# Layer-normed attention block followed by a routed mixture of expert MLPs

A Trainium2 kernel in raw Bass, and a series of changes to it. Each change is traced through the code, then its result is given.

The kernel normalises 128-token chunks, transposes them on the tensor engine, and keeps many float32 operands as a high and a low F16 part so that matmuls retain precision. Attention runs in pipelined units: scores and row maxima, exponentials on the scalar engine, value products in PSUM, then the output projection added into `acc`. The router forms the parts of one key per token in `bank[5]`; `expert_ids` and `ranks` turn the keys into an expert and a row `pos`, by which GpSimd scatters tokens to `xsort` and gathers results from `ysort`. The expert loop works on sorted 128-row tiles with weights that were split earlier and stored in `wsplit`. Five engine programs run in one block, and counting semaphores such as `act_cast`, `dve_ws`, `pool_const` and `dve_rt` order every hand-over between them.

## The inputs

The reference program's inputs, by name, type and shape:

~~~text
L0_attn_x: float32 [32, 256, 128]
L0_attn_Wq: float32 [256, 128]
L0_attn_Wkv_down: float32 [64, 128]
L0_attn_Wk_up: float32 [256, 64]
L0_attn_Wv_up: float32 [256, 64]
L0_attn_Wo: float32 [128, 256]
L0_ffn_wr: float32 [128]
L0_ffn_br: float32 []
L0_ffn_W1: float32 [8, 128, 512]
L0_ffn_b1: float32 [8, 512]
L0_ffn_W2: float32 [8, 512, 128]
L0_ffn_b2: float32 [8, 128]
~~~

## The kernel

This version passes the check below. Parts that the changes do not touch are left out, as marked.

~~~python
from contextlib import ExitStack
import concourse.bass as bass
from concourse import mybir
P = 128
F32 = mybir.dt.float32
F16 = mybir.dt.float16
I32 = mybir.dt.int32
ALU = mybir.AluOpType
ACT = mybir.ActivationFunctionType
AX = mybir.AxisListType
WS = 16.0
EPS = 1e-5
def attention_moe_block(nc, x, wqT, wkvd, wkupT, wvupT, woT, wr, br, W1, b1T, W2, b2, out):
    B, T, D = x.shape
    HD = 32
    NH = wqT.shape[1] // HD
    R = wkvd.shape[0]
    E, _, F = W1.shape
    NTOK = B * T
    NC = NTOK // P
    SB = 4 * P
    NSB = NTOK // SB
    HG = 4
    NG = NH // HG
    NU = NSB * NG
    UPI = 4
    NIT = NU // UPI
    LEAD = 13
    WSTEP = (4, 6, 8, 9, 11, 12, 14, 15)
    FC = F // P
    NT = NC + E
    NB = 7
    W1E = 2 * F + 8
    WE = W1E + 2 * F
    SCALE = float(HD) ** -0.5
# ... lines 36 to 39 left out
    xsort = nc.dram_tensor("xsort", (NT * P, D), F32).ap()
    ysort = nc.dram_tensor("ysort", (NT * P, D), F32).ap()
    wsplit = nc.dram_tensor("wsplit", (E, P, WE // 2), F32).ap()
    with ExitStack() as ctx:
        def sb(name, shape, dt):
            return ctx.enter_context(nc.sbuf_tensor(name, shape, dt))
        def sem(name):
            return ctx.enter_context(nc.semaphore(name))
# ... lines 48 to 55 left out
        padd = sb("padd", [P, 2, HG, T], F32)
        split = sb("split", [P, 2, 4, SB], F16)
        vt = sb("vt", [P, 2, 4, NH * HD], F32)
        oTh = sb("oTh", [P, 2, NG, SB], F16)
        oTl = sb("oTl", [P, 2, NG, SB], F16)
        lnl = sb("lnl", [P, T], F32)
        rinv = sb("rinv", [P, 2, T], F32)
        on = sb("on", [P, 2, T], F32)
        negm = sb("negm", [P, 2, P], F16)
        mT = sb("mT", [P, P], F16)
        wq_s = sb("wq_s", [D, 2, NH * HD], F16)
        wk_s = sb("wk_s", [D, 2, NH * HD], F16)
        wv_s = sb("wv_s", [D, 2, NH * HD], F16)
        wo_s = sb("wo_s", [P, 2, NG, D], F16)
        ident = sb("ident", [P, P], F32)
        ident16 = sb("ident16", [P, P], F16)
        ones = sb("ones", [P, P], F32)
        zrow = sb("zrow", [P, D], F32)
        wr_s = sb("wr_s", [D, 4], F16)
        sel = sb("sel", [P, E, P], F16)
        b1c = sb("b1c", [P, E * FC], F32)
        route = sb("route", [P, 184], F32)
        b2s = sb("b2s", [P, D], F16)
        pos = sb("pos", [P, NC], I32)
        texp = sb("texp", [P, 88], I32)
        stk_f = stk[:, :, :, :, :].rearrange("p a b c d -> p (a b c d)")
        prob_f = prob[:, :, :, :, :].rearrange("p a b c d -> p (a b c d)")
        padd_f = padd[:, :, :, :].rearrange("p a b c -> p (a b c)")
        wraw = stk_f[:, 12288:16384].bitcast(F32)
        wstage = [wraw[:, 0:1024], wraw[:, 1024:2048], prob_f[:, 0:1024], prob_f[:, 2560:3584]]
        wout = stk_f[:, 8192:12288].rearrange("p (a n) -> p a n", a=2)
        wout_f = stk_f[:, 8192:12288].bitcast(F32).rearrange("p (a n) -> p a n", a=2)
        wblk = wout.rearrange("p a (b s n) -> p a b s n", b=8, s=2)
        wq_f, wkup_f, wvup_f = prob_f[:, 1024:1280], prob_f[0:R, 1280:1536], prob_f[0:R, 1536:1792]
        wkvd_f, wo_f = prob_f[0:R, 1792:1920], prob_f[:, 1920:2176]
        wr_f, br_f = prob_f[:, 2176:2177], prob_f[:, 2304:2305]
        wr_i, wr_c, wr_d = prob_f[:, 2180:2181].bitcast(I32), prob_f[:, 2181:2182], prob_f[:, 2182:2183]
        b2_f = prob_f[:, 2432:2432 + D]
        stats = padd_f[:, 0:NC * 6].rearrange("p (c s) -> p c s", s=6)
        lnb = padd_f[:, 384:384 + NC * 6].rearrange("p (s c) -> p s c", c=NC)
        ones16 = padd_f[0:16, 768:768 + SB // 2].bitcast(F16)
        keys, kf, kgt, ef = (padd_f[:, 1024 + 64 * i:1088 + 64 * i] for i in range(4))
        ki = padd_f[:, 1280:1344].bitcast(I32)
        iota_ti = padd_f[:, 1472:1560].bitcast(I32)
        earlier = padd_f[:, 1736:1864]
        oTh_f = oTh[:, :, :, :].rearrange("p a b c -> p (a b c)").bitcast(F32)
        oTl_f = oTl[:, :, :, :].rearrange("p a b c -> p (a b c)").bitcast(F32)
        oh = oTh_f[:, 512:1024].rearrange("p (e c) -> p e c", e=E)
        cum = oTl_f[:, 512:1024].rearrange("p (e c) -> p e c", e=E)
        place = on[:, :, :].rearrange("p a t -> p (a t)")
        ct_e, iota_t, tsum = route[:, 0:8], route[:, 8:96], route[:, 96:184]
        n_e, nt_e, off_e, iota_e = (route[:, 96 + 8 * i:104 + 8 * i] for i in range(4))
        nt_i = route[:, 128:136].bitcast(I32)
        iota_ei = route[:, 136:144].bitcast(I32)
        upto = route[:, 144:144 + E + 1]
        posf = route[:, 96:160]
        cmp = xTh[:, 0:1408].bitcast(F32).rearrange("p (t e) -> p t e", e=E)
        xs = xTh[:, 0:2048].bitcast(F32).rearrange("p (a n) -> p a n", a=8)
        ys = xTh[:, 2048:4096].bitcast(F32).rearrange("p (a n) -> p a n", a=8)
        h32 = xTl[:, 0:2048].bitcast(F32).rearrange("p (a n) -> p a n", a=2)
        fTh = xTl[:, 2048:2560].rearrange("p (a n) -> p a n", a=4)
        fTl = xTl[:, 2560:3072].rearrange("p (a n) -> p a n", a=4)
        hh = split[:, 0, :, :]
        hl = split[:, 1, :, :]
        w2 = wf[:, 0:E * 2 * F]
        w1 = wf[:, E * 2 * F:E * 2 * F + NB * W1E].rearrange("p (a n) -> p a n", a=NB)
        w1_f = wf32[:, E * F:E * F + NB * W1E // 2].rearrange("p (a n) -> p a n", a=NB)
        yg = wf[:, 0:2048].bitcast(F32).rearrange("p (a c n) -> p a c n", a=2, c=4)
        psum = ctx.enter_context(nc.psum_tensor("psum", [P, 8, 512], F32))
        bank = [psum[:, i, :] for i in range(8)]
        sp_small = sem("sp_small")
        sp_x0 = [sem(f"sp_x0_{i}") for i in range(4)]
        sp_x = [sem(f"sp_x{i}") for i in range(4)]
# ... lines 129 to 199 left out
        def experts_of(first, count, engine):
            return nc.values_load_multi_w_load_instructions(
                texp[0:1, first + 2:first + 2 + count], engines=[engine], min_val=0, max_val=E - 1,
                skip_runtime_bounds_check_because="a count of 0 to 8 experts, limited to 7 on the chip")[1]
        block = ctx.enter_context(nc.Block())
        def unit_of(it, k):
            return it * UPI + k
        @block.sync
        def _(sp):
            def rows_of(dram, chunk, n):
                return dram[chunk * P:(chunk + n) * P, :].rearrange("(b p i) d -> p b i d", p=P, i=2)
            def acc_of(chunk, n):
                return acc[:, chunk:chunk + n, :].rearrange("p (b i) d -> p b i d", i=2)
            for s in range(4):
                sp.dma_start(acc_of(4 * s, 4), rows_of(x_rows, 4 * s, 4)).then_inc(sp_x0[s], 16)
            for dst, src in ((wq_f, wqT), (wkvd_f, wkvd), (wkup_f, wkupT), (wvup_f, wvupT),
                             (wo_f, woT), (b1c[:], b1T),
                             (b2_f[0:E], b2), (b2_f[32:32 + E], b2),
                             (wr_f, wr.rearrange("(p o) -> p o", o=1)), (br_f, br.partition_broadcast(P))):
                sp.dma_start(dst, src).then_inc(sp_small, 16)
            for q in range(1, 4):
                sp.dma_start(acc_of(q * NC // 4, NC // 4), rows_of(x_rows, q * NC // 4, NC // 4)).then_inc(sp_x[q], 16)
            def load_weights(e):
                sp.dma_start(wstage[e % 4][:, 0:F], W1[e]).then_inc(sp_w[e % 4], 16)
                sp.dma_start(wstage[e % 4][:, F:2 * F].rearrange("p (c d) -> p c d", c=FC),
                             W2[e].rearrange("(c p) d -> p c d", p=P)).then_inc(sp_w[e % 4], 16)
            def store_weights(e):
                sp.wait_ge(pool_lo, e + 1)
                sp.dma_start(wsplit[e, :, 0:F], wout_f[:, e % 2, 0:F]).then_inc(sp_ws[e % 2], 16)
                sp.dma_start(wsplit[e, :, W1E // 2:], wout_f[:, e % 2, F:2 * F]).then_inc(sp_ws[e % 2], 16)
            def store_zeros(i):
                rows = xsort[9 * P * i:9 * P * (i + 1), :].rearrange("(c p) d -> p c d", p=P)
                sp.dma_start(rows, zrow[:].unsqueeze(1).broadcast_to([P, 9, D])).then_inc(sp_zero, 16)
            def load_max(w, k):
                sp.wait_ge(act_mT, w + 1)
                sp.dma_start(stk[96:97, k % 4, 1, :, :], mT[0:16, :]).then_inc(sp_mrow, 16)
            def load_stack(v, k):
                def part(row, side, src):
                    sp.dma_start(stk[row:row + 32, k % 4, side, :, :], split[:, k % 2, src, :]
                                 ).then_inc(sp_stk[k % 4], 16)
# ... lines 240 to 249 left out
            def store_out(s, chunk, row):
                sp.wait_ge(dve_out, s + 1)
                sp.dma_start(out_rows[bass.ds(row, SB), :].rearrange("(b p i) d -> p b i d", p=P, i=2),
                             acc[:, bass.ds(chunk, 4), :].rearrange("p (b i) d -> p b i d", i=2)).then_inc(sp_out, 16)
            def load_w2(e, par, rounds):
                column = e * F if isinstance(e, int) else sp.snap(e * F)
                sp.wait_ge(pool_scat[par], 128 * rounds)
                sp.dma_start(wf32[:, bass.ds(column, F)], wsplit[bass.ds(e, 1), :, W1E // 2:].squeeze(0)
                             ).then_inc(sp_wf, 16)
# ... lines 259 to 281 left out
            def load_group(g):
                sp.dma_start(xs[:, 4 * (g % 2):4 * (g % 2) + 4, :],
                             xsort[4 * P * g:4 * P * (g + 1), :].rearrange("(c p) d -> p c d", p=P)
                             ).then_inc(sp_ld[g % 2], 16)
            def store_group(g):
                sp.wait_ge(dve_y, 4 * g + 4)
                sp.dma_start(ysort[4 * P * g:4 * P * (g + 1), :].rearrange("(c p) d -> p c d", p=P),
                             ys[:, 4 * (g % 2):4 * (g % 2) + 4, :]).then_inc(sp_st[g % 2], 16)
            def load_w1(t, e):
                if t >= NB:
                    sp.wait_ge(act_h32, t - NB + 1)
                sp.dma_start(w1_f[:, t % NB, :], wsplit[bass.ds(e, 1), :, 0:W1E // 2].squeeze(0)).then_inc(sp_w1[t % NB], 16)
            def experts():
# ... lines 295 to 300 left out
                load_w2(E - 1, 1, NIT // 2)
                sp.wait_ge(dve_rt, 3)
                for t0 in range(0, NT, 8):
                    ex = experts_of(t0, 8, mybir.EngineType.SP)
# ... lines 305 to 316 left out
            load_stack(1, 1)
            sp.wait_ge(act_cast, 3)
            sp.dma_start(wsplit[:, :, F:W1E // 2].rearrange("e p c -> p e c"),
                         b1c[:].rearrange("p (e c) -> p e c", e=E)).then_inc(sp_b1, 16)
            for e in range(E):
                if e == 6:
                    sp.wait_ge(pool_const, 8)
                    for j in range(2):
                        sp.dma_start(stk[96:97, j, 0, :, :], ones16[4 * j:4 * j + 4, :]).then_inc(sp_ones[0], 16)
# ... lines 326 to 347 left out
        def _(pool):
            c = [0]
            def step(ins):
                c[0] += 1
                ins.then_inc(pool_const, 1)
                pool.wait_ge(pool_const, c[0])
            step(nc.gpsimd.memset(ident[:], 0.0))
            step(nc.gpsimd.affine_select(out=ident[:], in_=ident[:], compare_op=ALU.not_equal, fill=1.0,
                                         base=0, pattern=[[-1, P]], channel_multiplier=1))
            step(nc.gpsimd.tensor_copy(ident16[:], ident[:]))
            step(nc.gpsimd.memset(ones[:], 1.0))
            step(nc.gpsimd.memset(ones16, 1.0))
            step(nc.gpsimd.memset(zrow[:], 0.0))
            step(nc.gpsimd.memset(earlier, 0.0))
            step(nc.gpsimd.affine_select(out=earlier, in_=earlier, compare_op=ALU.is_gt, fill=-1.0,
                                         base=0, pattern=[[1, P]], channel_multiplier=-1))
            step(nc.gpsimd.iota(iota_ei, pattern=[[1, E]], base=0, channel_multiplier=0))
            step(nc.gpsimd.iota(iota_ti, pattern=[[1, 88]], base=-2, channel_multiplier=0))
            step(nc.gpsimd.tensor_copy(iota_e, iota_ei))
            step(nc.gpsimd.tensor_copy(iota_t, iota_ti))
            pool.wait_ge(sp_small, 16 * 10)
            step(nc.gpsimd.tensor_copy(wr_i, wr_f))
            step(nc.gpsimd.tensor_copy(wr_c, wr_i))
            step(nc.gpsimd.tensor_scalar(wr_s[:, 0:1], wr_c, WS, None, ALU.mult))
            step(nc.gpsimd.tensor_tensor(wr_d, wr_f, wr_c, ALU.subtract))
            step(nc.gpsimd.tensor_scalar(wr_d, wr_d, WS, None, ALU.mult))
            step(nc.gpsimd.tensor_copy(wr_s[:, 1:2], wr_d))
            step(nc.gpsimd.tensor_tensor(wr_s[:, 2:3], wr_d, wr_s[:, 1:2], ALU.subtract))
            def norm(s):
                pool.wait_ge(dve_ln, s // 4 + 1)
                for ch in (4 * s + 2, 4 * s + 3):
                    ins = nc.gpsimd.tensor_scalar(xn_all[:, ch, :], acc[:, ch, :], lnb[:, 3, ch:ch + 1],
                                                  lnb[:, 4, ch:ch + 1], ALU.mult, ALU.add)
                ins.then_inc(pool_xn, 1)
            def weights_low(e):
                pool.wait_ge(act_w, e + 1)
                nc.gpsimd.tensor_tensor(
                    wblk[:, e % 2, :, 1, :], wstage[e % 4].rearrange("p (b n) -> p b n", b=8),
                    wblk[:, e % 2, :, 0, :], ALU.subtract).then_inc(pool_lo, 1)
            for s in range(NSB):
                norm(s)
                if s in WSTEP:
                    weights_low(WSTEP.index(s))
            for e in range(len(WSTEP), E):
                weights_low(e)
            step(nc.gpsimd.memset(sel[:], 0.0))
            for base in (0, -32):
                step(nc.gpsimd.affine_select(out=sel[:], in_=sel[:], compare_op=ALU.not_equal, fill=WS,
                                             base=base, pattern=[[-1, E], [0, P]], channel_multiplier=1))
            def hidden_low(t, k):
                pool.wait_ge(dve_hh, t + 1)
                nc.gpsimd.tensor_tensor(hl[:, k, :], h32[:, k % 2, :], hh[:, k, :], ALU.subtract).then_inc(pool_hl, 1)
            def hidden_lows():
                with pool.Fori(0, NT // 4) as it:
                    for k in range(4):
                        hidden_low(it * 4 + k, k)
            def scatter(j):
                g = j // 8
                if j % 8 == 0 and g >= 2:
                    pool.wait_ge(pool_scat[g % 2], 128 * (g // 2))
                nc.gpsimd.indirect_dma_start(
                    out=xsort, out_offset=bass.IndirectOffsetOnAxis(ap=pos[:, j:j + 1], axis=0),
                    in_=xn_all[:, j, :], in_offset=None).then_inc(pool_scat[g % 2], 16)
            def gather(s, i):
                if s >= 2 and i == 0:
                    pool.wait_ge(dve_out, s - 1)
                j = 4 * s + i
                nc.gpsimd.indirect_dma_start(
                    out=yg[:, s % 2, i, :], out_offset=None, in_=ysort,
                    in_offset=bass.IndirectOffsetOnAxis(ap=pos[:, j:j + 1], axis=0)
                ).then_inc(pool_g[s % 2], 16)
            for u in range(NU):
                if u == 2:
                    pool.wait_ge(dve_rt, 2)
                    pool.wait_ge(sp_zero, 16 * 8)
                if u == NU // 2:
                    hidden_lows()
                    for par in range(2):
                        pool.wait_ge(sp_st[par], 16 * NT // 8)
                done = 0
                for n in range(8):
                    bb, h = n // 4, n % 4
                    if u < NU - 2 and n in (1, 3, 5, 6):
                        pool.wait_ge(act_exp, 8 * u + n + 1)
                        if h == 1 and u > 0:
                            pool.wait_ge(pe_pv, 2 * (u - 1) + bb + 1)
                        hs = slice(h - n % 2, h + 1)
                        nc.gpsimd.tensor_tensor(padd[:, bb, hs], prob[:, bb, hs, 0, :], prob[:, bb, hs, 1, :],
# ... lines 436 to 444 left out
        def _(act):
            n = [0]
            def cast(dst, src, scale):
                n[0] += 1
                nc.scalar.activation(dst, src, ACT.Copy, scale=scale).then_inc(act_cast, 1)
            def norm(s):
                for ch in (4 * s, 4 * s + 1):
                    ins = nc.scalar.activation(xn_all[:, ch, :], acc[:, ch, :], ACT.Identity,
                                               scale=lnb[:, 3, ch:ch + 1], bias=lnb[:, 4, ch:ch + 1])
                ins.then_inc(act_xn, 1)
            def evac(s):
                act.wait_ge(pe_xT, s + 1)
                nc.scalar.activation(xTh[:, s * SB:(s + 1) * SB], bank[2 + s % 3], ACT.Copy).then_inc(act_xTh, 1)
            def expert_weights(e):
                act.wait_ge(sp_w[e % 4], 32 * (e // 4 + 1))
                if e >= 2:
                    act.wait_ge(sp_ws[e % 2], 32 * (e // 2))
                nc.scalar.activation(wblk[:, e % 2, :, 0, :], wstage[e % 4].rearrange("p (b n) -> p b n", b=8),
                                     ACT.Copy, scale=WS)
                nc.scalar.activation(wstage[e % 4], wstage[e % 4], ACT.Copy, scale=WS).then_inc(act_w, 1)
            def q_high(v, k, b=6):
                act.wait_ge(pe_q, v + 1)
                nc.scalar.activation(split[:, k % 2, 1, :], bank[b], ACT.Copy,
                                     scale=1.0 / WS).then_inc(act_qh, 1)
            def k_high(v, k, b=7):
                act.wait_ge(pe_k, v + 1)
                if not isinstance(v, int) or v >= 2:
                    j = (k + 2) % 4
                    act.wait_ge(sp_stk[j], (v - 2 - j) * 24 + 96)
                nc.scalar.activation(split[:, k % 2, 2, :], bank[b], ACT.Copy,
                                     scale=1.0 / WS).then_inc(act_kh, 1)
            def root(q):
                cols = slice(q * NC // 4, (q + 1) * NC // 4)
                act.wait_ge(dve_var, q + 1)
                nc.scalar.activation(lnb[:, 2, cols], lnb[:, 1, cols], ACT.Sqrt).then_inc(act_sd, 1)
            def v_copy(v, k):
                act.wait_ge(pe_v, v + 1)
                if not isinstance(v, int) or v >= 4:
                    act.wait_ge(pe_pv, v * 2 - 4 - 2 * (k % 2))
                nc.scalar.activation(vt[:, (k // 2) % 2, 2 * (k % 2):2 * (k % 2) + 2, :].rearrange("p a c -> p (a c)"),
                                     bank[6], ACT.Copy, scale=1.0 / WS).then_inc(act_v, 1)
            def exp(u, n, first):
                act.wait_ge(pe_st, 8 * u + n + 1)
                bb, h = n // 4, n % 4
                if h == 0 and not first:
                    act.wait_ge(pe_pv, 2 * (u - 1) + bb + 1)
                nc.scalar.activation(prob[:, bb, h, :, :].rearrange("p a c -> p (a c)"), bank[2 + n % 2],
                                     ACT.Exp, scale=SCALE).then_inc(act_exp, 1)
# ... lines 493 to 501 left out
            def o_high(b, k, bb, s):
                act.wait_ge(dve_on, b + 1)
                if k % 2 == 0 and (not isinstance(s, int) or s >= 2):
                    act.wait_ge(pe_wo, s - 1)
                nc.scalar.activation(oTh[:, (k // 2) % 2, k % 2, bb * T:(bb + 1) * T], on[:, bb, :],
                                     ACT.Copy).then_inc(act_oh, 1)
            def max_T(w, b=4):
                act.wait_ge(pe_mT, w + 1)
                if not isinstance(w, int) or w > 0:
                    act.wait_ge(sp_mrow, 16 * w)
                nc.scalar.activation(mT[0:16, :], bank[b][:, 0:64].bitcast(F16)[0:16, :],
                                     ACT.Copy).then_inc(act_mT, 1)
# ... lines 514 to 544 left out
            def hidden_out(t):
                act.wait_ge(pe_h, t + 1)
                if t >= 2:
                    act.wait_ge(pool_hl, t - 1)
                b1 = w1_f[:, t % NB, F:F + FC]
                for fc in range(FC):
                    f = slice(fc * P, (fc + 1) * P)
                    ins = nc.scalar.activation(h32[:, t % 2, f], bank[4 + (t + 2) % 4][:, f], ACT.Relu,
                                               bias=b1[:, fc:fc + 1])
                ins.then_inc(act_h32, 1)
            root(0)
            for s in range(NSB):
                act.wait_ge(dve_ln, s // 4 + 1)
                norm(s)
                if s == 0:
                    act.wait_ge(sp_small, 16 * 10)
                    act.wait_ge(dve_set, 1)
                    cast(wq_s[:, 0, :], wq_f, WS)
                    cast(wo_s[:, 0, :, :].rearrange("p g d -> p (g d)"), wo_f, WS)
                    cast(b1c[:], b1c[:], WS)
                    cast(b2s[0:E, :], b2_f[0:E, :], WS)
                    cast(b2s[32:32 + E, :], b2_f[32:32 + E, :], WS)
                    act.wait_ge(pe_fold, 1)
                    cast(wk_s[:, 0, :], bank[6][:, 0:256], WS)
                    cast(wv_s[:, 0, :], bank[6][:, 256:512], WS)
                evac(s)
                if s == 1:
                    k_high(0, 0)
                    q_high(0, 0)
                if s == 2:
                    k_high(1, 1)
                    q_high(1, 1)
                if s == 4:
                    v_copy(0, 0)
                    k_high(2, 2)
# ... lines 580 to 605 left out
        def _(dve):
            V = nc.vector
# ... lines 608 to 611 left out
            c = [0]
            def step(ins):
                c[0] += 1
                ins.then_inc(dve_keys, 1)
                dve.wait_ge(dve_keys, c[0])
            def statistics(s):
                if s < 4:
                    dve.wait_ge(sp_x0[s], 16)
                else:
                    dve.wait_ge(sp_x[s // 4], 16)
                for ch in range(4 * s, 4 * s + 4):
                    V.bn_stats(stats[:, ch:ch + 1, :], acc[:, ch:ch + 1, :]).then_inc(dve_stat, 1)
            def variance(q):
                ch = slice(q * NC // 4, (q + 1) * NC // 4)
                dve.wait_ge(dve_stat, (q + 1) * NC // 4)
                me, m2e, mo, m2o = (stats[:, ch, i] for i in (1, 2, 4, 5))
                V.tensor_tensor(lnb[:, 5, ch], me, mo, ALU.add).then_inc(dve_stat2, 1)
# ... lines 629 to 634 left out
                V.scalar_tensor_tensor(lnb[:, 1, ch], lnb[:, 2, ch], 1.0 / D, lnb[:, 1, ch],
                                       ALU.mult, ALU.add).then_inc(dve_var, 1)
            def scale_bias(q):
                ch = slice(q * NC // 4, (q + 1) * NC // 4)
                dve.wait_ge(act_sd, q + 1)
                step(V.reciprocal(lnb[:, 3, ch], lnb[:, 2, ch]))
                dve.wait_ge(dve_var, q + 1)
                V.scalar_tensor_tensor(lnb[:, 4, ch], lnb[:, 0, ch], -1.0, lnb[:, 3, ch],
                                       ALU.mult, ALU.mult).then_inc(dve_ln, 1)
                dve.wait_ge(dve_ln, q + 1)
            def low_T(s):
                dve.wait_ge(act_xTh, s + 1)
                cols = slice(s * SB, (s + 1) * SB)
                V.tensor_tensor(xTl[:, cols], bank[2 + s % 3], xTh[:, cols], ALU.subtract).then_inc(dve_xTl, 1)
            def low_part(v, k, done, high, idx_h, idx_l, b):
                dve.wait_ge(high, v + 1)
                V.scalar_tensor_tensor(split[:, k % 2, idx_l, :], bank[b], 1.0 / WS,
                                       split[:, k % 2, idx_h, :], ALU.mult, ALU.subtract
                                       ).then_inc(done, 1)
            def q_low(v, k, b=6):
                low_part(v, k, dve_ql, act_qh, 1, 3, b)
            def k_low(v, k, b=7):
                low_part(v, k, dve_kl, act_kh, 2, 0, b)
            def low(dst, src, high, scale):
                V.scalar_tensor_tensor(dst, src, scale, high, ALU.mult, ALU.subtract).then_inc(dve_ws, 1)
            def weight_lows():
                dve.wait_ge(act_cast, 5)
                low(wq_s[:, 1, :], wq_f, wq_s[:, 0, :], WS)
                low(wo_s[:, 1, :, :].rearrange("p g d -> p (g d)"), wo_f,
                    wo_s[:, 0, :, :].rearrange("p g d -> p (g d)"), WS)
                low(b2s[32:32 + E, :], b2_f[32:32 + E, :], b2s[32:32 + E, :], WS)
                dve.wait_ge(act_cast, 7)
                low(wk_s[:, 1, :], bank[6][:, 0:256], wk_s[:, 0, :], WS)
                low(wv_s[:, 1, :], bank[6][:, 256:512], wv_s[:, 0, :], WS)
            def expert_ids():
                dve.wait_ge(pool_const, 12)
                dve.wait_ge(pe_key, NSB)
                step(V.reduce_sum(keys, bank[5][:, 0:6 * NC].rearrange("p (c s) -> p c s", s=6), AX.X))
                step(V.tensor_scalar(keys, keys, 1.0 / WS, br_f, ALU.mult, ALU.add))
                step(V.tensor_copy(ki, keys))
                step(V.tensor_copy(kf, ki))
                step(V.tensor_tensor(kgt, kf, keys, ALU.is_gt))
                step(V.tensor_tensor(kf, kf, kgt, ALU.subtract))
                step(V.tensor_copy(ki, kf))
                step(V.tensor_scalar(ki, ki, E - 1, None, ALU.bitwise_and))
                step(V.tensor_copy(ef, ki))
                V.tensor_tensor(oh, ef.unsqueeze(1).broadcast_to([P, E, NC]),
                                iota_e.unsqueeze(2).broadcast_to([P, E, NC]), ALU.is_equal).then_inc(dve_rt, 1)
            def ranks(part):
                if part == 0:
                    dve.wait_ge(pe_rank, 1)
                    dve.wait_ge(dve_rt, 1)
                    V.tensor_tensor_scan(cum.rearrange("p e c -> p (e c)"), place,
                                         bank[4], 0.0, ALU.mult, ALU.add).then_inc(dve_rank, 1)
                    dve.wait_ge(dve_rank, 1)
                    step(V.tensor_copy(upto[:, 1:E + 1], cum[:, :, NC - 1]))
                    step(V.tensor_tensor(n_e, upto[:, 1:E + 1], upto[:, 0:E], ALU.subtract))
                    step(V.tensor_scalar(nt_e, n_e, float(P - 1), None, ALU.add))
                    step(V.tensor_copy(nt_i, nt_e))
                if part == 1:
                    step(V.tensor_scalar(nt_i, nt_i, 7, None, ALU.arith_shift_right))
                    step(V.tensor_copy(nt_e, nt_i))
                    step(V.tensor_tensor_scan(ct_e, ones[:, 0:E], nt_e, 0.0, ALU.mult, ALU.add))
                    step(V.tensor_tensor(off_e, ct_e, nt_e, ALU.subtract))
                    step(V.scalar_tensor_tensor(off_e, off_e, float(P), upto[:, 0:E], ALU.mult, ALU.subtract))
                    step(V.tensor_tensor(cum, cum, off_e.unsqueeze(2).broadcast_to([P, E, NC]), ALU.add))
                if part == 2:
                    V.tensor_tensor(cum, bank[5].rearrange("p (e c) -> p e c", e=E), cum, ALU.add).then_inc(dve_rank, 1)
                    dve.wait_ge(dve_rank, 2)
                    step(V.tensor_tensor(cum, cum, oh, ALU.mult))
                if part == 3:
                    step(V.reduce_sum(posf, cum.rearrange("p e c -> p c e"), AX.X))
                    V.tensor_copy(pos[:], posf).then_inc(dve_rt, 1)
            def tile_experts():
                dve.wait_ge(pe_v, 6)
                step(V.tensor_tensor(cmp, ct_e.unsqueeze(1).broadcast_to([P, 88, E]),
                                     iota_t.unsqueeze(2).broadcast_to([P, 88, E]), ALU.is_le))
                step(V.reduce_sum(tsum, cmp, AX.X))
                step(V.tensor_scalar(tsum, tsum, float(E - 1), None, ALU.min))
                V.tensor_copy(texp[:], tsum).then_inc(dve_rt, 1)
            def row_max(w, n, k):
                dve.wait_ge(pe_s, 8 * w + n + 1)
                bb, h = n // 4, n % 4
                col = 4 * h + 2 * bb
                if n == 0 and (not isinstance(w, int) or w >= 2):
                    dve.wait_ge(pe_mT, w - 1)
                V.tensor_reduce(negm[:, k % 2, col:col + 2], bank[n % 2].rearrange("p (a c) -> p a c", a=2),
                                AX.X, ALU.max, negate=True).then_inc(dve_max, 1)
            def normalise(b, par):
                dve.wait_ge(act_rinv, b + 1)
                if not isinstance(b, int) or b >= 2:
                    dve.wait_ge(act_oh, b - 1)
                    dve.wait_ge(dve_ol, b - 1)
                V.tensor_tensor(on[:, par, :], bank[4 + par][:, 0:T], rinv[:, par, :], ALU.mult
                                ).then_inc(dve_on, 1)
            def o_low(b, k, bb):
                dve.wait_ge(act_oh, b + 1)
                dst = (slice(None), (k // 2) % 2, k % 2, slice(bb * T, (bb + 1) * T))
                V.tensor_tensor(oTl[dst], on[:, bb, :], oTh[dst], ALU.subtract).then_inc(dve_ol, 1)
            def residual(s):
                dve.wait_ge(pe_wo, s + 1)
                a4 = acc[:, bass.ds(s * 4, 4), :]
                V.scalar_tensor_tensor(a4, bank[7].rearrange("p (c d) -> p c d", c=4), 1.0 / WS, a4,
                                       ALU.mult, ALU.add).then_inc(dve_acc, 1)
            def key_add(u, n):
                bb, h = n // 4, n % 4
                dve.wait_ge(act_exp, 8 * u + n + 1)
                if n % 4 == 0 or n == 7:
                    if not isinstance(u, int) or u > 0:
                        dve.wait_ge(pe_pv, 2 * (u - 1) + bb + 1)
                V.tensor_tensor(padd[:, bb, h], prob[:, bb, h, 0, :], prob[:, bb, h, 1, :],
                                ALU.add).then_inc(dve_add, 1)
            def expert_sum(s, par):
                dve.wait_ge(dve_acc, s + 1)
                dve.wait_ge(pool_g[par], (s - par) * 32 + 64)
                a4 = acc[:, bass.ds(s * 4, 4), :]
                V.scalar_tensor_tensor(a4, yg[:, par, :, :], 1.0 / (WS * WS), a4, ALU.mult, ALU.add
                                       ).then_inc(dve_out, 1)
# ... lines 753 to 787 left out
            def tok_high(t):
                dve.wait_ge(pe_fT, t + 1)
                if t >= 4:
                    dve.wait_ge(pe_h, t - 3)
                V.tensor_copy(fTh[:, t % 4, :], bank[t % 2][:, 0:P]).then_inc(dve_fTh, 1)
            def tok_low(t):
                dve.wait_ge(dve_fTh, t + 1)
                V.tensor_tensor(fTl[:, t % 4, :], bank[t % 2][:, 0:P], fTh[:, t % 4, :], ALU.subtract
                                ).then_inc(dve_fTl, 1)
            def hid_high(t):
                dve.wait_ge(act_h32, t + 1)
                if t >= 4:
                    dve.wait_ge(pe_y, t - 3)
                V.tensor_copy(hh[:, t % 4, :], h32[:, t % 2, :]).then_inc(dve_hh, 1)
            def y_out(t):
                dve.wait_ge(pe_y, t + 1)
                if t % 4 == 0 and t >= 8:
                    dve.wait_ge(sp_st[t // 4 % 2], t // 8 * 16)
                V.reduce_sum(ys[:, t % 8, :], bank[2 + t % 2][:, 0:2 * D].rearrange("p (a d) -> p d a", a=2), AX.X
                             ).then_inc(dve_y, 1)
            def finish_unit(u):
                for bb in range(2):
                    normalise(2 * u + bb, bb)
                    o_low(2 * u + bb, 3, bb)
# ... lines 812 to 873 left out
        def _(pe):
            mm = nc.tensor.matmul
            pe.wait_ge(sp_small, 16 * 10)
            mm(bank[6][:, 0:256], wkvd_f, wkup_f, start=True, stop=True)
            mm(bank[6][:, 256:512], wkvd_f, wvup_f, start=True, stop=True).then_inc(pe_fold, 1)
            pe.wait_ge(pool_const, 4)
            def split_mm(dst, lh, ll, rh, rl):
                mm(dst, lh, rh, start=True, stop=False)
                mm(dst, lh, rl, start=False, stop=False)
                return mm(dst, ll, rh, start=False, stop=True)
            def proj_q(v, sbv, k, b=6):
                cols, toks = slice(k % 2 * P, (k % 2 + 1) * P), bass.ds(sbv * SB, SB)
                split_mm(bank[b], wq_s[:, 0, cols], wq_s[:, 1, cols], xTh[:, toks], xTl[:, toks]
                         ).then_inc(pe_q, 1)
            def proj_k(v, sbv, k, b=7):
                cols, toks = slice(k % 2 * P, (k % 2 + 1) * P), bass.ds(sbv * SB, SB)
                split_mm(bank[b], wk_s[:, 0, cols], wk_s[:, 1, cols], xTh[:, toks], xTl[:, toks]
                         ).then_inc(pe_k, 1)
            def token_T(s):
                pe.wait_ge(act_xn, s + 1)
                pe.wait_ge(pool_xn, s + 1)
                if s >= 3:
                    pe.wait_ge(dve_xTl, s - 2)
                for i in range(4):
                    ins = nc.tensor.transpose(bank[2 + s % 3][:, i * P:(i + 1) * P], xn_all[:, s * 4 + i, :], ident[:])
                ins.then_inc(pe_xT, 1)
            def token_keys(s):
                pe.wait_ge(dve_xTl, s + 1)
                for c in range(4 * s, 4 * s + 4):
                    toks = slice(c * P, (c + 1) * P)
                    mm(bank[5][:, 6 * c:6 * c + 3], xTh[:, toks], wr_s[:, 0:3], start=True, stop=True)
                    ins = mm(bank[5][:, 6 * c + 3:6 * c + 6], xTl[:, toks], wr_s[:, 0:3], start=True, stop=True)
                ins.then_inc(pe_key, 1)
            def proj_v(v, sbv, k, qdone):
                pe.wait_ge(dve_ql, qdone)
                for i in range(2):
                    t = bass.ds(sbv * SB + (2 * (k % 2) + i) * P, P)
                    ins = split_mm(bank[6][:, i * 256:(i + 1) * 256], xTh[:, t], xTl[:, t],
                                   wv_s[:, 0, :], wv_s[:, 1, :])
                ins.then_inc(pe_v, 1)
            def scores(w, n, k, wslot_round):
                bb, h = n // 4, n % 4
                s = k % 4
                if n == 0:
# ... lines 918 to 920 left out
                for qc in range(2):
                    t0 = bb * T
                    ins = mm(bank[n % 2][:, qc * T:(qc + 1) * T],
                             stk[0:96, s, 1, h, t0 + qc * P:t0 + (qc + 1) * P],
                             stk[0:96, s, 0, h, t0:t0 + T], start=True, stop=True)
                ins.then_inc(pe_s, 1)
            def scores_T(u, n, k):
                bb, h = n // 4, n % 4
# ... lines 929 to 932 left out
                for kc in range(2):
                    t0 = bb * T
                    ins = mm(bank[2 + n % 2][:, kc * T:(kc + 1) * T],
                             stk[0:97, k % 4, 0, h, t0 + kc * P:t0 + (kc + 1) * P],
                             stk[0:97, k % 4, 1, h, t0:t0 + T], start=True, stop=True)
                ins.then_inc(pe_st, 1)
            def values(b, k, bb, vdone, mdone=None):
                pe.wait_ge(act_exp, b * 4 + 4)
                pe.wait_ge(act_v, vdone)
# ... lines 942 to 951 left out
            def sums(u, bb, late):
# ... lines 953 to 958 left out
                for h in range(HG):
                    ins = mm(bank[4 + bb][h * HD:(h + 1) * HD, T:2 * T], ones[:, 0:HD], padd[:, bb, h, :],
                             start=True, stop=True)
                ins.then_inc(pe_pv, 1)
            def transpose_max(w, k, b=4):
                pe.wait_ge(dve_max, 8 * w + 8)
                if not isinstance(w, int) or w > 1:
                    pe.wait_ge(dve_on, 2 * w - 3)
                nc.tensor.transpose(bank[b][:, 0:64].bitcast(F16), negm[:, k % 2, :], ident16[:]).then_inc(pe_mT, 1)
            def out_proj(s, sbp, kdone):
                pe.wait_ge(dve_kl, kdone)
                pe.wait_ge(dve_ol, 4 * s + 4)
                for tc in range(4):
                    t = slice(tc * P, (tc + 1) * P)
                    i = 0
                    for g in range(NG):
                        for o, w in ((oTh, 0), (oTl, 0), (oTh, 1)):
                            ins = mm(bank[7][:, t], o[:, sbp, g, t], wo_s[:, w, g, :], start=(i == 0), stop=(i == 5))
                            i += 1
                ins.then_inc(pe_wo, 1)
            def body(it, half, first, last):
                for k in range(UPI):
# ... lines 981 to 1021 left out
            def tok_T(t):
                if t % 4 == 0:
                    pe.wait_ge(sp_ld[t // 4 % 2], t // 8 * 16 + 16)
                nc.tensor.transpose(bank[t % 2][:, 0:P], xs[:, t % 8, :], ident[:]).then_inc(pe_fT, 1)
            def hidden(t):
                pe.wait_ge(sp_w1[t % NB], t // NB * 16 + 16)
                pe.wait_ge(dve_fTl, t + 1)
                for fc in range(FC):
# ... lines 1030 to 1034 left out
                    ins = mm(dst, lo, fTh[:, t % 4, :], start=False, stop=True)
                ins.then_inc(pe_h, 1)
            def output(t, e):
                pe.wait_ge(pool_hl, t + 1)
# ... lines 1039 to 1042 left out
                for fc in range(FC):
                    hi_lo = w2[:, bass.ds(e * 2 * F + 2 * fc * P, 2 * P)]
                    hi = w2[:, bass.ds(e * 2 * F + 2 * fc * P, P)]
                    f = slice(fc * P, (fc + 1) * P)
                    if fc < FC - 1:
                        mm(dst[:, 0:2 * D], hh[:, k, f], hi_lo, start=(fc == 0), stop=False)
                    mm(dst[:, 0:D], hl[:, k, f], hi, start=False, stop=False)
                mm(dst[:, 0:D], sel[:, bass.ds(e, 1), :].squeeze(1), b2s[:], start=False, stop=False)
                ins = mm(dst[:, 0:2 * D], hh[:, k, f], hi_lo, start=False, stop=True)
                ins.then_inc(pe_y, 1)
            for s in range(NSB):
                token_T(s)
                if s >= 1:
                    if s == 1:
                        pe.wait_ge(dve_ws, 5)
                        pe.wait_ge(pool_const, 19)
                    token_keys(s - 1)
                if s == 1:
                    proj_k(0, 0, 0)
                    proj_q(0, 0, 0)
                if s == 2:
                    pe.wait_ge(dve_kl, 1)
                    proj_k(1, 0, 1)
                    pe.wait_ge(dve_ql, 1)
                    proj_q(1, 0, 1)
                if s == 4:
                    proj_v(0, 0, 0, 2)
                    pe.wait_ge(dve_kl, 2)
# ... lines 1071 to 1083 left out
            for n in range(2):
                scores_T(0, n, 0)
            pe.wait_ge(dve_rt, 1)
            ohf = oh.rearrange("p e c -> p (e c)")
            mm(bank[5], earlier, ohf, start=True, stop=True)
            mm(bank[4], ones[:], ohf, start=True, stop=True).then_inc(pe_rank, 1)
            for n in range(2, LEAD - 8):
                scores(1, n, 1, 0)
            pe.wait_ge(sp_ones[1], 32)
            body(0, 0, True, False)
            with pe.Fori(1, NIT // 2) as it:
                body(it, 0, False, False)
            pe.wait_ge(dve_rt, 3)
            pe.wait_ge(dve_max, 8 * (NU // 2 - 1) + LEAD + 8)
            tok_T(0)
# ... lines 1099 to 1122 left out
def kernel(**inputs):
# ... lines 1124 to 1128 left out
    def by_dim(w):
        n = w.shape[1]
        w = w.reshape(heads // group, group, w.shape[0] // heads, n)
        return np.ascontiguousarray(w.transpose(3, 0, 2, 1).reshape(n, -1))
# ... lines 1133 to 1149 left out
    args = [nc.dram_tensor(n, v.shape, mybir.dt.from_np(v.dtype), kind="ExternalInput").ap()
            for n, v in arrays.items()]
    out = nc.dram_tensor("out", a["L0_attn_x"].shape, F32, kind="ExternalOutput").ap()
# ... lines 1153 to 1156 left out
~~~

## The check

Each version is built for the chip and then run in the instruction-level simulator with its race detector on. The run must end, and the outputs must be finite and agree with the reference within bounds. A version can fail by a data race (a PSUM bank conflict among them), a semaphore race, a deadlock, NaN or inf, wrong values, a read of memory that it has not written, or a refusal by the build. The simulator fills memory that was never written with NaN and refuses most reads of bytes that still belong to an earlier tile.

## Change 1, to the kernel above

~~~diff
--- before.py
+++ after.py
@@ -71,7 +71,8 @@
         ident16 = sb("ident16", [P, P], F16)
         ones = sb("ones", [P, P], F32)
         zrow = sb("zrow", [P, D], F32)
-        wr_s = sb("wr_s", [D, 4], F16)
+        posf = sb("posf", [P, NC], F32)
+        wr_s = sb("wr_s", [D, 2], F16)
         sel = sb("sel", [P, E, P], F16)
         b1c = sb("b1c", [P, E * FC], F32)
         route = sb("route", [P, 184], F32)
@@ -89,7 +90,6 @@
         wq_f, wkup_f, wvup_f = prob_f[:, 1024:1280], prob_f[0:R, 1280:1536], prob_f[0:R, 1536:1792]
         wkvd_f, wo_f = prob_f[0:R, 1792:1920], prob_f[:, 1920:2176]
         wr_f, br_f = prob_f[:, 2176:2177], prob_f[:, 2304:2305]
-        wr_i, wr_c, wr_d = prob_f[:, 2180:2181].bitcast(I32), prob_f[:, 2181:2182], prob_f[:, 2182:2183]
         b2_f = prob_f[:, 2432:2432 + D]
         stats = padd_f[:, 0:NC * 6].rearrange("p (c s) -> p c s", s=6)
         lnb = padd_f[:, 384:384 + NC * 6].rearrange("p (s c) -> p s c", c=NC)
@@ -108,7 +108,6 @@
         nt_i = route[:, 128:136].bitcast(I32)
         iota_ei = route[:, 136:144].bitcast(I32)
         upto = route[:, 144:144 + E + 1]
-        posf = route[:, 96:160]
         cmp = xTh[:, 0:1408].bitcast(F32).rearrange("p (t e) -> p t e", e=E)
         xs = xTh[:, 0:2048].bitcast(F32).rearrange("p (a n) -> p a n", a=8)
         ys = xTh[:, 2048:4096].bitcast(F32).rearrange("p (a n) -> p a n", a=8)
@@ -365,14 +364,6 @@
             step(nc.gpsimd.iota(iota_ti, pattern=[[1, 88]], base=-2, channel_multiplier=0))
             step(nc.gpsimd.tensor_copy(iota_e, iota_ei))
             step(nc.gpsimd.tensor_copy(iota_t, iota_ti))
-            pool.wait_ge(sp_small, 16 * 10)
-            step(nc.gpsimd.tensor_copy(wr_i, wr_f))
-            step(nc.gpsimd.tensor_copy(wr_c, wr_i))
-            step(nc.gpsimd.tensor_scalar(wr_s[:, 0:1], wr_c, WS, None, ALU.mult))
-            step(nc.gpsimd.tensor_tensor(wr_d, wr_f, wr_c, ALU.subtract))
-            step(nc.gpsimd.tensor_scalar(wr_d, wr_d, WS, None, ALU.mult))
-            step(nc.gpsimd.tensor_copy(wr_s[:, 1:2], wr_d))
-            step(nc.gpsimd.tensor_tensor(wr_s[:, 2:3], wr_d, wr_s[:, 1:2], ALU.subtract))
             def norm(s):
                 pool.wait_ge(dve_ln, s // 4 + 1)
                 for ch in (4 * s + 2, 4 * s + 3):
@@ -564,6 +555,7 @@
                     cast(b1c[:], b1c[:], WS)
                     cast(b2s[0:E, :], b2_f[0:E, :], WS)
                     cast(b2s[32:32 + E, :], b2_f[32:32 + E, :], WS)
+                    cast(wr_s[:, 0:1], wr_f, WS)
                     act.wait_ge(pe_fold, 1)
                     cast(wk_s[:, 0, :], bank[6][:, 0:256], WS)
                     cast(wv_s[:, 0, :], bank[6][:, 256:512], WS)
@@ -658,18 +650,19 @@
             def low(dst, src, high, scale):
                 V.scalar_tensor_tensor(dst, src, scale, high, ALU.mult, ALU.subtract).then_inc(dve_ws, 1)
             def weight_lows():
-                dve.wait_ge(act_cast, 5)
+                dve.wait_ge(act_cast, 6)
                 low(wq_s[:, 1, :], wq_f, wq_s[:, 0, :], WS)
                 low(wo_s[:, 1, :, :].rearrange("p g d -> p (g d)"), wo_f,
                     wo_s[:, 0, :, :].rearrange("p g d -> p (g d)"), WS)
                 low(b2s[32:32 + E, :], b2_f[32:32 + E, :], b2s[32:32 + E, :], WS)
-                dve.wait_ge(act_cast, 7)
+                low(wr_s[:, 1:2], wr_f, wr_s[:, 0:1], WS)
+                dve.wait_ge(act_cast, 8)
                 low(wk_s[:, 1, :], bank[6][:, 0:256], wk_s[:, 0, :], WS)
                 low(wv_s[:, 1, :], bank[6][:, 256:512], wv_s[:, 0, :], WS)
             def expert_ids():
                 dve.wait_ge(pool_const, 12)
                 dve.wait_ge(pe_key, NSB)
-                step(V.reduce_sum(keys, bank[5][:, 0:6 * NC].rearrange("p (c s) -> p c s", s=6), AX.X))
+                step(V.reduce_sum(keys, bank[5][:, 0:2 * NC].rearrange("p (c s) -> p c s", s=2), AX.X))
                 step(V.tensor_scalar(keys, keys, 1.0 / WS, br_f, ALU.mult, ALU.add))
                 step(V.tensor_copy(ki, keys))
                 step(V.tensor_copy(kf, ki))
@@ -703,8 +696,8 @@
                     dve.wait_ge(dve_rank, 2)
                     step(V.tensor_tensor(cum, cum, oh, ALU.mult))
                 if part == 3:
-                    step(V.reduce_sum(posf, cum.rearrange("p e c -> p c e"), AX.X))
-                    V.tensor_copy(pos[:], posf).then_inc(dve_rt, 1)
+                    step(V.reduce_sum(posf[:], cum.rearrange("p e c -> p c e"), AX.X))
+                    V.tensor_copy(pos[:], posf[:]).then_inc(dve_rt, 1)
             def tile_experts():
                 dve.wait_ge(pe_v, 6)
                 step(V.tensor_tensor(cmp, ct_e.unsqueeze(1).broadcast_to([P, 88, E]),
@@ -901,8 +894,8 @@
                 pe.wait_ge(dve_xTl, s + 1)
                 for c in range(4 * s, 4 * s + 4):
                     toks = slice(c * P, (c + 1) * P)
-                    mm(bank[5][:, 6 * c:6 * c + 3], xTh[:, toks], wr_s[:, 0:3], start=True, stop=True)
-                    ins = mm(bank[5][:, 6 * c + 3:6 * c + 6], xTl[:, toks], wr_s[:, 0:3], start=True, stop=True)
+                    mm(bank[5][:, 2 * c:2 * c + 2], xTh[:, toks], wr_s[:], start=True, stop=False)
+                    ins = mm(bank[5][:, 2 * c:2 * c + 2], xTl[:, toks], wr_s[:], start=False, stop=True)
                 ins.then_inc(pe_key, 1)
             def proj_v(v, sbv, k, qdone):
                 pe.wait_ge(dve_ql, qdone)
@@ -1054,8 +1047,7 @@
                 token_T(s)
                 if s >= 1:
                     if s == 1:
-                        pe.wait_ge(dve_ws, 5)
-                        pe.wait_ge(pool_const, 19)
+                        pe.wait_ge(dve_ws, 6)
                     token_keys(s - 1)
                 if s == 1:
                     proj_k(0, 0, 0)
~~~

The change replaces the GpSimd three-part split of the router weight with a two-column split in `wr_s` made by `cast` and `low`, accumulates both token products in two `bank[5]` columns, and gives `posf` its own buffer. Two things are to be checked: whether every wait on `act_cast`, `dve_ws` and `pool_const` matches the new counts, and whether the keys stay accurate enough for the rounding in `expert_ids`.

`cast` now runs eight times at `s == 0`: `wq_s`, `wo_s`, `b1c`, `b2s` twice, `wr_s`, `wk_s`, `wv_s`. `sp.wait_ge(act_cast, 3)` still names `b1c`, 6 covers `wr_s[:, 0:1]`, and 8 covers `wk_s` and `wv_s`. `weight_lows` increments `dve_ws` six times, the fourth for `wr_s[:, 1:2]`, against `pe.wait_ge(dve_ws, 6)`. The `step` calls on Pool reach 12 before the norms, and the printed waits on `pool_const` ask for 4, 8 and 12. Every printed wait is reached and covers what it guards.

Column 0 of `wr_s` is `WS * wr_f` in F16 and column 1 is the remainder, about 22 bits together, as `xTh` and `xTl` hold for the tokens. Columns `2 * c` and `2 * c + 1` collect all four products, because the `start=False` matmul adds where the first one wrote. The next chunk's `start=True` clears written-bits over the bank but no data (the Trainium skill, "PSUM — Partial Sum Buffer"), so finished pairs survive. Scaling by `1.0 / WS` is exact, so the weight split adds an error of about 2^-22 of each term, the size that the token split already gave; a key could round to another expert if it lies that close to an integer.

Verdict: it passes the check.

Result: the version passed the check.

## Change 2, on top of change 1

~~~diff
--- before.py
+++ after.py
@@ -555,7 +555,6 @@
                     cast(b1c[:], b1c[:], WS)
                     cast(b2s[0:E, :], b2_f[0:E, :], WS)
                     cast(b2s[32:32 + E, :], b2_f[32:32 + E, :], WS)
-                    cast(wr_s[:, 0:1], wr_f, WS)
                     act.wait_ge(pe_fold, 1)
                     cast(wk_s[:, 0, :], bank[6][:, 0:256], WS)
                     cast(wv_s[:, 0, :], bank[6][:, 256:512], WS)
@@ -650,7 +649,7 @@
             def low(dst, src, high, scale):
                 V.scalar_tensor_tensor(dst, src, scale, high, ALU.mult, ALU.subtract).then_inc(dve_ws, 1)
             def weight_lows():
-                dve.wait_ge(act_cast, 6)
+                dve.wait_ge(act_cast, 5)
                 low(wq_s[:, 1, :], wq_f, wq_s[:, 0, :], WS)
                 low(wo_s[:, 1, :, :].rearrange("p g d -> p (g d)"), wo_f,
                     wo_s[:, 0, :, :].rearrange("p g d -> p (g d)"), WS)
~~~

The change removes the `cast` that writes `wr_s[:, 0:1]` and lowers the first `act_cast` wait in `weight_lows` from 6 to 5. Two things are to be checked: whether `wr_s[:, 0:1]` is written before `low` and `token_keys` read it, and whether `act_cast` can reach the 8 that the second wait in `weight_lows` requires.

The removed `cast` was the writer of `wr_s[:, 0:1]`. `low(wr_s[:, 1:2], wr_f, wr_s[:, 0:1], WS)` still stands in `weight_lows` and takes that column as its `high` input, and `low` writes only column 1. The casts of `wq_s`, `wo_s`, `b1c` and the two of `b2s` bring `act_cast` to 5, so `dve.wait_ge(act_cast, 5)` opens. The vector engine then issues the lows for `wq_s`, `wo_s` and `b2s`, and as the fourth the one for `wr_s`. It reads a column of `wr_s` that was never filled.

After those five casts come only `wk_s` and `wv_s`, which bring `act_cast` to 7. `dve.wait_ge(act_cast, 8)` cannot open; `dve_ws` would stay at 4 and `pe.wait_ge(dve_ws, 6)` would hold the tensor engine. That second fault lies behind the first, because the `wr_s` low precedes the wait for 8 on the same queue. The run breaks at the read of `wr_s`.

Verdict: it reads memory that it has not written, or goes out of bounds.

Result: the version read memory that it had not written, or went out of bounds.

~~~text
RuntimeError: Attempt to read data for sbuf tensor wr_s (id: 31) accessed memory that's uninitialized
~~~

## Change 3, on top of change 1

~~~diff
--- before.py
+++ after.py
@@ -108,6 +108,7 @@
         nt_i = route[:, 128:136].bitcast(I32)
         iota_ei = route[:, 136:144].bitcast(I32)
         upto = route[:, 144:144 + E + 1]
+        posf = route[:, 96:160]
         cmp = xTh[:, 0:1408].bitcast(F32).rearrange("p (t e) -> p t e", e=E)
         xs = xTh[:, 0:2048].bitcast(F32).rearrange("p (a n) -> p a n", a=8)
         ys = xTh[:, 2048:4096].bitcast(F32).rearrange("p (a n) -> p a n", a=8)
~~~

The change binds the name `posf` a second time, to columns 96 to 159 of `route`, after the buffer of that name has been allocated. Two things are to be checked: whether every value in those columns of `route` has had its last use when part 3 of `ranks` writes `posf`, and whether `posf[:]` on this slice gives the `reduce_sum` and `tensor_copy` the shape they need.

Columns 96 to 159 of `route` also carry `n_e`, `nt_e`, `off_e` and `iota_e` (96 to 127), `nt_i` (128 to 135), `iota_ei` (136 to 143) and `upto` (144 to 152). Pool has finished with `iota_ei` and `iota_e` when `dve.wait_ge(pool_const, 12)` opens, and `oh` takes `iota_e` in `expert_ids`, which `dve.wait_ge(dve_rt, 1)` in part 0 of `ranks` sees finished. Part 0 of `ranks` uses `n_e`; part 1 reads `nt_i`, `nt_e` and `upto` for the last time and adds `off_e` into `cum`. Each of those part 1 instructions is a `step`, whose wait on `dve_keys` holds the vector queue until it completes. Part 2 touches `bank[5]`, `cum` and `oh`, so part 3 overwrites only spent values. `tsum` covers the same columns, but `tile_experts` fills it before reading it, on that same queue; `pos` is the second increment of `dve_rt` and `texp` the third, so the copy out of `posf` stands in front of the `cmp` step, whose completion the in-order queue awaits before `tsum` is written.

The slice is `[P, 64]`, and `posf[:]` keeps all 64 columns. The reduction of `cum` over `e` yields `NC` = 64 values per partition, and `pos` is `[P, NC]`. The `reduce_sum` is itself a `step`, so `V.tensor_copy(pos[:], posf[:])` starts on finished sums.

Verdict: it passes the check.

Result: the version passed the check.
